# A change to a kernel

A Trainium2 kernel in raw Bass. Each change is traced through the code before it is run; then its result is given, and at the end why.

## The inputs

From the reference program:

~~~python
kernel_name = 'mk_flamingo_gated_d2_seqx_r4_f7f0a2'
~~~

The reference program's inputs, by name, type and shape:

~~~text
x: float32 [8, 256, 256]
ctx_1024: float32 [8, 120, 256]
mask_Bx1x1xS2_ff0: float32 [8, 1, 1, 120]
g_xattn: float32 [2]
g_ffn: float32 [2]
L0_xattn_Wq: float32 [256, 256]
L0_xattn_bq: float32 [256]
L0_xattn_Wk: float32 [256, 256]
L0_xattn_bk: float32 [256]
L0_xattn_Wv: float32 [256, 256]
L0_xattn_bv: float32 [256]
L0_xattn_Wo: float32 [256, 256]
L0_xattn_bo: float32 [256]
L0_ffn_router_w: float32 [256, 8]
L0_ffn_w_gate: float32 [8, 256, 688]
L0_ffn_w_up: float32 [8, 256, 688]
L0_ffn_w_down: float32 [8, 688, 256]
L1_xattn_Wq: float32 [256, 256]
L1_xattn_bq: float32 [256]
L1_xattn_Wk: float32 [256, 256]
L1_xattn_bk: float32 [256]
L1_xattn_Wv: float32 [256, 256]
L1_xattn_bv: float32 [256]
L1_xattn_Wo: float32 [256, 256]
L1_xattn_bo: float32 [256]
L1_ffn_router_w: float32 [8, 256]
L1_ffn_w1_all: float32 [8, 256, 256]
L1_ffn_w2_all: float32 [8, 256, 256]
~~~

## The kernel

This version passes the check below. Parts that the changes do not touch are left out, as marked.

~~~python
from contextlib import ExitStack
import concourse.bass as bass
from concourse import mybir
F32 = mybir.dt.float32
BF16 = mybir.dt.bfloat16
I32 = mybir.dt.int32
U32 = mybir.dt.uint32
ALU = mybir.AluOpType
ACT = mybir.ActivationFunctionType
X = mybir.AxisListType.X
P = 128
NEG = -1000000000.0
def need(eng, sem, value):
    if not isinstance(value, int) or value > 0:
        eng.wait_ge(sem, value)
def apart(eng, passed, *waits):
    for sem, v in waits:
        need(eng, sem, v)
    if any(not isinstance(v, int) for _, v in waits):
        eng.sem_inc(passed, 1)
def flamingo_kernel(nc, x, ctx_rows, mask, g_xattn, g_ffn, attn_w, attn_b, router_w, experts, out):
    NB, S, D = x.shape
    K = ctx_rows.shape[1]
    H = 16
    DH = D // H
    HP = P // DH
    KT = D // P
    NT = NB * S // P
    QT = S // P
    NU = NT
    Q4 = 32
    NE = router_w[0].shape[1]
    TOPK = 2
    HID = [experts[0][0].shape[2], experts[1][0].shape[2]]
    KD = [-(-h // P) for h in HID]
    ROWS = NT * P * TOPK
    EARLY = 5
    N1 = -(-(EARLY * NT * P // NB * TOPK - NE * (P - 1)) // P)
    HALF = P // 2
    most = {x: min(NE, (ROWS // P - x) * P // (HALF + 1)) for x in range(ROWS // P - NE + 1, ROWS // P + 1)}
    FULL = min(f for f in range(ROWS // P) if all(2 * max(x - f, 0) + n <= NE for x, n in most.items()))
    BLOCKS = FULL + NE
    NSEG = NE + 1
    F2 = FULL - N1
    LIST2 = 36
    REGION = NT * P + P
    DX = D + 2
    UPW = [2 * HID[0], HID[1]]
    EW = [KT * UPW[l] + KD[l] * D for l in range(2)]
    U3 = 3
    RING = 12
    NSEM = 6
    UX = (U3, RING)
    assert BLOCKS % RING == 0 and RING % NSEM == 0 and U3 < NSEM
    assert QT == 2 and KT == 2 and N1 < BLOCKS
    xs_dram = nc.dram_tensor("xs_dram", [NE * REGION + P, DX], F32, kind="Internal").ap()
    ys_dram = nc.dram_tensor("ys_dram", [ROWS + BLOCKS * P, D], F32, kind="Internal").ap()
    es = ExitStack()
    with es:
        def sb(name, shape, dt=F32):
            return es.enter_context(nc.sbuf_tensor(name, shape, dt))
        def sem(name):
            return es.enter_context(nc.semaphore(name))
# ... lines 64 to 150 left out
        spare = sb("spare", [P, BLOCKS])
        xid = sb("xid", [P, RING])
        dest_i = sb("dest_i", [P, RING], I32)
# ... lines 154 to 192 left out
        ps = es.enter_context(nc.psum_tensor("ps", [P, 8, 512], F32))
# ... lines 194 to 224 left out
        p_s = sem("scores_psum")
        p_m = sem("maxT_psum")
        p_e = sem("shifted_scores_psum")
        p_pv = [sem(f"ctx_psum_half{h}") for h in range(2)]
        p_o = sem("o_psum")
        p_x2, p_lg, p_rk = (sem(n) for n in ("xn2T_psum", "logits_psum", "rank_psum"))
        a_k, a_xnT, a_q, a_ctx = (sem(n) for n in ("k_sb_ready", "xn1T_ready", "q_ready", "ctxT_ready"))
# ... lines 232 to 263 left out
        d_xid = sem("block_tokens_read")
        g_dest = sem("block_rows_ready")
        block = es.enter_context(nc.Block())
        BANK_C = ((0, 1), (5, 7))
        BANK_K = (((4, 5), (7, 7)), ((4, 2), (0, 1)))
        def value_rows(b):
            return v_early[0:K, b, :, :, :] if b < 2 else v_late[0:K, b - 2, :, :, :]
        BANK_V = (6, 7, 5)
        def out_psum(G):
            return ps[:, (5, 2)[G // NU], 0:D] if G % NU == NU - 1 else ps[:, 1, 0:D]
        def x2_psum(G):
            if G % NU == NU - 1:
                return ps[:, 5, KT * P:2 * KT * P] if G < NU else ps[:, 2, 0:KT * P]
            return ps[:, 6, 0:KT * P]
        LAST_LOGITS = ((7, 6, 3), (5, 5, 5))
        def rank_psum(B, n):
            return ps[:, 3, n * NE:(n + 1) * NE]
        FILL_V = {0: 2, 1: 3, 4: 4, 5: 5, 6: 6, 7: 7}
        BY_V = 3
        def at(u):
            return u // 2, u % 2 == 0, u // 2 + 1 < NB
        def run_blocks(l, step):
            for j in range(BLOCKS):
                step(j, j % U3, j == 0, j == BLOCKS - 1)
        J0 = (0, BLOCKS)
        def loads(l, j):
            n = [sum(1 if i < FULL else 2 for i in range(j % NSEM, z, NSEM)) for z in (BLOCKS, j + 1)]
            return n[0] * l + n[1]
        def stored(l, j):
            return D_y[j % NSEM], 16 * (BLOCKS // NSEM * l + j // NSEM + 1)
        def block_x(l, j):
            return (xg, xg_ring)[l][:, j % UX[l], :]
        def block_y(l, j):
            return (y_sb, y_ring)[l][:, j % UX[l], :]
        def scattered(B, t):
            return D_sc[B % NB][t], 32 * (B // NB + 1)
        UP = [[(0, 0, 344), (1, HID[0], 344), (2, 344, 344), (3, HID[0] + 344, 344)], [(0, 0, HID[1])]]
        REST = HID[0] - (KD[0] - 1) * P
        LAST_K = HALF + REST
        DOWN = [[(c, c * P, P if c < KD[0] - 1 else LAST_K) for c in range(KD[0])],
                [(c, c * P, P) for c in range(KD[1])]]
        assert KD == [6, 2] and REST <= HALF and HID[1] == KD[1] * P
        WS0 = (4, BLOCKS)
        def by_weights(l, j):
            return WS0[l] <= j < FULL
        def by_tokens(l, j):
            return len([i for i in range(j) if not by_weights(l, i)])
        OLD0 = by_tokens(0, BLOCKS)
        act_w = share[:, 0:KD[0] * P]
        stage_gate = w_att[:, 0:2, :, :].rearrange("p a k n -> p (a k n)").rearrange("p (k n) -> p k n", k=KT)
# ... lines 314 to 316 left out
        def set_bank(j, n):
            return 3 * ((j - WS0[0]) % 2) + n
        def load_expert(eng, l, e, pace):
            loaded = L_last if l == 0 and e == NE - 1 else L_exp
# ... lines 321 to 337 left out
        SP_PADS = (NE // 2, NE // 2 + 1)
        PAD_AT = (4, 6)
        def write_pad(eng, e):
            row = eng.value_load(pad_i[0:1, e:e + 1], min_val=0, max_val=NE * REGION - P)
            eng.dma_start(xs_dram[bass.ds(row, P), :], zrow).then_inc(D_pad, 16)
        @block.sync
        def _(sp):
            xv = x.rearrange("b (t p) d -> p (b t) d", p=P)
            def load_att(l, i, s):
                sp.dma_start(w_att[:, i, :, :], attn_w[l][i].rearrange("(k p) n -> p k n", p=P)).then_inc(s, 16)
            def load_wo(l):
                for m in range(2):
                    sp.dma_start(w_att[64 * m:64 * m + 64, 3, :, :],
                                 attn_w[l][3][P * m:P * m + P, :].rearrange("(h r) n -> r h n", h=2)).then_inc(L_wo, 16)
            def load_ctx(h):
                sp.dma_start(ctx_sb[0:K, 4 * h:4 * h + 4, :],
                             ctx_rows[4 * h:4 * h + 4, :, :].rearrange("b k d -> k b d")).then_inc(L_ctx[h], 16)
# ... lines 355 to 372 left out
            for l in range(2):
                for e in range(NE - 1 if l == 0 else NE):
# ... lines 375 to 377 left out
                    def pace(i):
                        if i % 2 == 0:
                            sp.wait_ge(p_o, NU * l + min(2 * e + 1 + i // 2, NU - 3))
                        else:
                            sp.wait_ge(p_s, NU * l + min(2 * e + 3 + i // 2, NU - 1))
                    load_expert(sp, l, e, pace)
                def load_block(j):
                    J, U = J0[l] + j, UX[l]
# ... lines 386 to 457 left out
        def _(g):
# ... lines 459 to 481 left out
            def ramp(t, n, step, base, per):
                return g.iota(t, pattern=[[step, n]], base=base, channel_multiplier=per,
                              allow_small_or_imprecise_dtypes=True)
            def late_consts():
# ... lines 486 to 498 left out
                ramp(tokid[:], NT, TOPK * P, 0, TOPK).then_inc(C_g, 1)
                ramp(spare[:], BLOCKS, P, ROWS, 1).then_inc(C_g, 1)
                ramp(rest_no[:], F2, 1, 0, 0).then_inc(C_g, 1)
                g.memset(seg_row[:, NE:NSEG], float(NE * REGION)).then_inc(C_g, 1)
# ... lines 503 to 505 left out
            def part_consts():
                g.tensor_copy(ident_b[:], ident[:]).then_inc(C_sel, 1)
                g.tensor_copy(sel_sum[:], sel[:]).then_inc(C_sum, 1)
                for n in range(4):
                    for part in range(1, 3):
                        g.wait_ge(C_sum, 2 * n + part)
                        g.affine_select(out=sel_sum[:], in_=sel_sum[:], compare_op=ALU.not_equal, fill=-1.0,
                                        base=-Q4 * n - 4 * part, pattern=[[-1, 4]], channel_multiplier=1).then_inc(C_sum, 1)
                g.wait_ge(C_sum, 9)
                g.tensor_copy(sel_rows[:, :, :], sel_sum[:, :].unsqueeze(2).to_broadcast([P, 4, K])).then_inc(C_sel, 1)
            def rstd(mv, ve, out_, nm, ready, s_ve, s_pw, v_, s_out):
                g.tensor_scalar(nm, mv[0], -1.0, None, ALU.mult).then_inc(s_ve, 1)
                g.tensor_scalar(ve, mv[1], 1e-5, None, ALU.add).then_inc(s_ve, 1)
                g.wait_ge(s_ve, 2 * v_)
                g.tensor_tensor(out_, ve, ready, ALU.pow).then_inc(s_pw, 1)
                g.wait_ge(s_pw, v_)
                g.tensor_tensor(nm, nm, out_, ALU.mult).then_inc(s_out, 1)
            def ln1_rstd(B):
                f = B % 2
                g.wait_ge(d_mv1, 2 * B + 2)
                need(g, a_xn1, B - 1)
                rstd((mv1[:, f, :, 0], mv1[:, f, :, 1]), ve1[:, f, :], rstd1[:, f, :], nm1[:, f, :], mhalf[:],
                     g_ve1, g_pw1, B + 1, g_rs1)
            def ln2_rstd(G):
                qt = G % 2
                g.wait_ge(d_mv2, G + 1)
                need(g, a_xn2, G - 1)
                rstd((mv2[:, qt, 0:1], mv2[:, qt, 1:2]), ve2[:, qt:qt + 1], rstd2[:, qt:qt + 1], nm2[:, qt:qt + 1],
                     mhalf[:, 0:1], g_ve2, g_pw2, G + 1, g_rs2)
            def scatter_rows(B, t, k):
                s = (NU * (B // NB) + 2 * (B % NB)) % 6
                g.indirect_dma_start(xs_dram, bass.IndirectOffsetOnAxis(ap=slot_now[:, B % 2, t, k:k + 1], axis=0),
                                     xn2[:, s + t, :], None).then_inc(scattered(B, t)[0], 16)
            def token_numbers(B):
                b = B % NB
                s = (NU * (B // NB) + 2 * b) % 6
                g.wait_ge(d_e0, B + 1)
                g.tensor_copy(xn2[:, s:s + 2, D], tokid[:, 2 * b:2 * b + 2]).then_inc(g_id, 1)
                g.wait_ge(g_id, B + 1)
                g.wait_ge(d_slot, B + 1)
            def add_results(b, k):
                g.wait_ge(a_wy, 2 * (b - BY_V) + k + 1)
                if k:
                    g.wait_ge(g_sum, 2 * (b - BY_V) + 1)
                g.tensor_tensor(x_sb[:, 2 * b:2 * b + 2, :], x_sb[:, 2 * b:2 * b + 2, :], yg[:, b, :, k, :],
                                ALU.add).then_inc(g_sum, 1)
            def store_block(l, j):
                J = J0[l] + j
                w = J % RING
                g.wait_ge(d_xid, J + 1)
                if j >= NSEM:
                    g.wait_ge(*stored(l, j - NSEM))
                g.tensor_scalar(dest_i[:, w:w + 1], xid[:, w:w + 1], spare[:, j:j + 1], None, ALU.min).then_inc(g_dest, 1)
                g.wait_ge(g_dest, J + 1)
                g.wait_ge(e_y, J + 1)
                g.indirect_dma_start(ys_dram, bass.IndirectOffsetOnAxis(ap=dest_i[:, w:w + 1], axis=0),
                                     block_y(l, j), None).then_inc(stored(l, j)[0], 16)
            for l in range(2):
                if l == 1:
                    g.memset(v_late[:, :, :, 1, :], 1.0).then_inc(C_vz, 1)
                ln1_rstd(NB * l)
                if l == 0:
                    part_consts()
                ln1_rstd(NB * l + 1)
                if l == 0:
                    late_consts()
                for u in range(NU):
                    b, even, nxt = at(u)
                    B, G = NB * l + b, NU * l + u
                    if even:
                        if b >= 3:
                            token_numbers(B - 3)
                            scatter_rows(B - 3, 0, 0)
                        if l == 1 and BY_V <= b + 2 < NB:
                            add_results(b + 2, 1)
                        if b >= 3:
                            g.wait_ge(p_e, G + 1)
                            scatter_rows(B - 3, 0, 1)
                        if u == NU - 2:
                            g.wait_ge(p_o, G)
                            scatter_rows(B - 3, 1, 0)
                        if u > 0:
                            ln2_rstd(G - 1)
                        if b + 2 < NB:
                            ln1_rstd(B + 2)
                    else:
                        if b >= 3:
                            scatter_rows(B - 3, 1, 0 if u < NU - 1 else 1)
                        if l == 1 and BY_V <= b + 3 < NB:
                            add_results(b + 3, 0)
                        if b >= 3 and u < NU - 1:
                            g.wait_ge(p_e, G + 1)
                            scatter_rows(B - 3, 1, 1)
                        ln2_rstd(G - 1)
                B5, B6, B7 = (NB * l + NB - n for n in (3, 2, 1))
                def up_done(j, n):
                    g.wait_ge(b_up, 4 * j + n if l == 0 else 4 * BLOCKS + j + 1)
                token_numbers(B5)
                scatter_rows(B5, 0, 0)
                up_done(0, 2)
                scatter_rows(B5, 0, 1)
                ln2_rstd(NU * l + NU - 1)
                for h in range(2):
                    g.wait_ge(p_pv[h], NU * (l + 1))
                g.memset(zrow, 0.0).then_inc(g_z, 1)
                g.wait_ge(g_z, 2 * l + 1)
                g.memset(zrow[:, D:D + 1], 1000000.0).then_inc(g_z, 1)
                up_done(1, 1)
                scatter_rows(B5, 1, 0)
                if l == 0:
                    up_done(2, 1)
                    scatter_rows(B5, 1, 1)
                    store_block(l, 0)
                    token_numbers(B6)
                    for n in range(4):
                        up_done(2 + n, 3)
                        scatter_rows(B6, n // 2, n % 2)
                        store_block(l, 1 + n)
                    token_numbers(B7)
                    for n in range(4):
                        up_done(6 + n, 3)
                        scatter_rows(B7, n // 2, n % 2)
                        store_block(l, 5 + n)
                    for j in range(9, BLOCKS):
                        store_block(l, j)
                else:
                    scatter_rows(B5, 1, 1)
                    token_numbers(B6)
                    for n in range(4):
                        scatter_rows(B6, n // 2, n % 2)
                    token_numbers(B7)
                    for n in range(4):
                        scatter_rows(B7, n // 2, n % 2)
                    for j in range(BLOCKS):
                        store_block(l, j)
        @block.scalar
        def _(a):
            q_b, k_b, v_b, o_b = attn_b[0]
            a.dma_start(bk[:, 0, :], k_b).then_inc(L_qk, 16)
            a.dma_start(bq[:, 0, :], q_b).then_inc(L_qk, 16)
            a.dma_start(gates[:, 0:2], g_xattn.unsqueeze(0).to_broadcast([P, 2])).then_inc(L_gates, 16)
            a.dma_start(gates[:, 2:4], g_ffn.unsqueeze(0).to_broadcast([P, 2])).then_inc(L_gates, 16)
            a.wait_ge(C_mf, 1)
            for g in range(4):
                a.dma_start(mask_f[Q4 * g:Q4 * g + 3, :, :], mask.unsqueeze(0).to_broadcast([3, NB, K])).then_inc(L_mask, 16)
            a.dma_start(mask_col[0:K, :], mask.rearrange("b k -> k b"), allow_slow_non_contiguous=True).then_inc(L_mcol, 16)
            a.wait_ge(C_id, 2)
            a.activation(first_act[:, :], ident[:, 0:1], ACT.Identity, scale=ident[:, 0:1])
            for l in range(2):
                def ctx_evac(h):
                    for k in range(KT):
                        a.wait_ge(p_ctx, 4 * l + 2 * h + k + 1)
                        a.copy(ctxT[:, k, 4 * h:4 * h + 4, :].rearrange("p b n -> p (b n)"),
                               ps[:, BANK_C[h][k], 0:4 * K]).then_inc(a_ctx, 1)
                def k_evac(h, m):
                    a.wait_ge(p_k, 4 * l + 2 * h + m + 1)
                    a.activation(kT_all[:, 4 * h:4 * h + 4, m, :], ps[:, BANK_K[l][h][m], 0:4 * K].rearrange("p (b n) -> p b n", b=4),
                                 ACT.Identity, bias=bk[:, l, m:m + 1]).then_inc(a_k, 1)
                def ln1_apply(B):
                    b, f = B % NB, B % 2
                    a.wait_ge(g_rs1, B + 1)
                    need(a, p_xnT, B)
                    for t in range(2):
                        i = a.activation(xn1[:, t, :], x_sb[:, 2 * b + t, :], ACT.Identity, bias=nm1[:, f, t:t + 1],
                                         scale=rstd1[:, f, t:t + 1])
                    i.then_inc(a_xn1, 1)
                def xnT_evac(B, bank):
                    a.wait_ge(p_xnT, B + 1)
                    need(a, p_q, 2 * B)
                    a.copy(xn1T[:, :, :], ps[:, bank, :].rearrange("p (k n) -> p k n", k=KT)).then_inc(a_xnT, 1)
                def q_evac(B, banks):
                    need(a, p_e, 2 * B - 2)
                    a.wait_ge(C_q, l + 1)
                    for m in range(KT):
                        a.wait_ge(p_q, 2 * B + m + 1)
                        for e in range(2):
                            i = a.activation(qT[:, B % 2, m, e, :], ps[:, banks[m], 0:S], ACT.Identity,
                                             bias=bq4[:, l, m, e:e + 1], scale=qs[:, e:e + 1])
                    i.then_inc(a_q, 1)
                def max_evac(G):
                    a.wait_ge(p_m, G + 1)
                    need(a, p_e, G)
                    a.copy(mT, ps[:, 0, 0:P]).then_inc(a_m, 1)
                def exp(G, h):
                    a.wait_ge(p_e, G + 1)
                    need(a, p_pv[h], G)
                    src = ps[0:K, 4 + 2 * h:6 + 2 * h, :]
                    dst = probs[0:K, h, :, :, :].rearrange("p g j q -> p g (j q)")
                    b = G % NU // 2
                    if l == 0:
                        a.activation(dst, src, ACT.Exp, bias=mask_col[0:K, b:b + 1]).then_inc(a_e[h], 1)
                    else:
                        a.activation(dst, src, ACT.Exp).then_inc(a_e[h], 1)
                def ln2_apply(G):
                    qt = G % 2
                    a.wait_ge(g_rs2, G + 1)
                    need(a, p_x2, G - 5)
                    if G // 2 >= 3:
                        a.wait_ge(*scattered(G // 2 - 3, qt))
                    a.activation(xn2[:, G % 6, 0:D], x_sb[:, G % NU, :], ACT.Identity, bias=nm2[:, qt:qt + 1],
                                 scale=rstd2[:, qt:qt + 1]).then_inc(a_xn2, 1)
                def x2_evac(G):
                    a.wait_ge(p_x2, G + 1)
                    need(a, p_lg, G)
                    a.copy((xn2T_last if G % NU >= NU - 2 else xn2T)[:, :, :],
                           x2_psum(G).rearrange("p (k n) -> p k n", k=KT)).then_inc(a_x2, 1)
                def weigh(b, k):
                    a.wait_ge(D_gl[b], 16)
                    a.wait_ge(C_v, 8)
                    for t in range(2):
                        i = a.activation(yg[:, b, t, k, :], yg[:, b, t, k, :], ACT.Copy, scale=wcomb[:, 2 * b + t, k:k + 1])
                    i.then_inc(a_wy, 1)
# ... lines 718 to 745 left out
                for u in range(NU):
                    b, even, nxt = at(u)
                    B, G = B0 + b, G0 + u
# ... lines 749 to 771 left out
                def last_pad(n):
                    a.wait_ge(d_pad, l + 1)
                    a.wait_ge(g_z, 2 * l + 2)
                    write_pad(a, SP_PADS[l] + n)
                def top_exp():
                    a.wait_ge(d_top, l + 1)
                    a.activation(top8[:, :, :], top8[:, :, :], ACT.Exp).then_inc(f_exp, 1)
                def stage_weights(j, part, off):
                    src = w_all[:, bass.ds(off - EW[0], KT * UPW[0])].rearrange("p (k g n) -> p k g n", k=KT, g=2)
                    first = j == WS0[0]
                    if part == 0:
                        a.wait_ge(*((p_o, NU) if first else (b_up, 4 * (j - 1) + 1)))
                        a.copy(stage_gate[:, :, :], src[:, :, 0, 0:4 * P]).then_inc(a_stage, 1)
                    if part == 1:
                        a.wait_ge(*((p_o, NU) if first else (b_up, 4 * (j - 1) + 2)))
                        a.copy(stage_up[:, :, :], src[:, :, 1, 0:4 * P]).then_inc(a_stage, 1)
                    if part == 2:
                        a.wait_ge(*((p_lg, NU) if first else (b_up, 4 * (j - 1) + 4)))
                        for k in range(KT):
                            end = stage_end[:, k, :]
                            a.copy(end.rearrange("p (g n) -> p g n", g=3)[:, 0:3:2, :], src[:, k, :, 4 * P:5 * P])
                            i = a.copy(end[:, P:2 * P].rearrange("p (g n) -> p g n", g=2)[:, :, 0:REST], src[:, k, :, 5 * P:5 * P + REST])
                        i.then_inc(a_stage, 1)
                def stage_offset(j):
                    if j == N1:
                        a.wait_ge(d_l2, 17)
                    return a.value_load(woff_i[0:1, j:j + 1], min_val=EW[0], max_val=NE * EW[0])
                def gates_by_weights(j):
                    more = j + 1 < FULL
                    if more:
                        off = stage_offset(j + 1)
                    a.wait_ge(b_up, 4 * j + 1)
                    a.wait_ge(e_h, 2 * j - 1)
                    a.activation(act_w[:, 0:4 * P], ps[:, set_bank(j, 0), :], ACT.Silu).then_inc(e_act, 1)
                    if more:
                        stage_weights(j + 1, 0, off)
                        stage_weights(j + 1, 1, off)
                    a.wait_ge(b_up, 4 * j + 4)
                    a.wait_ge(e_h, 2 * j)
                    if j == WS0[0]:
                        a.wait_ge(b_hT, 2 * by_tokens(0, j))
                    a.activation(act_w[:, 4 * P:5 * P], ps[:, set_bank(j, 2), 0:P], ACT.Silu)
                    a.activation(act_w[HALF:LAST_K, 5 * P:6 * P], ps[0:REST, set_bank(j, 2), P:2 * P],
                                 ACT.Silu).then_inc(e_act, 1)
                    if more:
                        stage_weights(j + 1, 2, off)
                def gates_by_tokens(j):
                    for q in range(2):
                        a.wait_ge(b_up, 4 * j + 2 * q + 1)
                        need(a, e_h, 2 * j - 1 + q)
                        a.activation(act_sb[:, 344 * q:344 * q + 344], ps[:, 2 * q, 0:344], ACT.Silu).then_inc(e_act, 1)
                    if j < 2:
                        x2_evac(G1 - 1 + j)
                    a.wait_ge(b_hT, 2 * by_tokens(0, j) + 1)
                    need(a, b_y, j)
                    a.copy(hT[:, 0:4, :], ps[:, 4, 0:4 * P].rearrange("p (c n) -> p c n", c=4)).then_inc(e_hT, 1)
                def blk0(j, u, first, last):
                    if by_weights(0, j):
                        gates_by_weights(j)
                    else:
                        gates_by_tokens(j)
                    if j + 1 == WS0[0]:
                        off = stage_offset(j + 1)
                        for part in range(3):
                            stage_weights(j + 1, part, off)
                    if first:
                        ln2_apply(G1)
                    if 0 <= j - PAD_AT[0] < NE - SP_PADS[0]:
                        last_pad(j - PAD_AT[0])
                    if last:
                        top_exp()
                def hT_evac(j):
                    a.wait_ge(b_hT, 2 * OLD0 + by_tokens(1, j) + 1)
                    need(a, b_y, BLOCKS + j - 1)
                    a.copy(hT[:, KD[1] * (j % 2):KD[1] * (j % 2) + KD[1], :],
                           ps[:, 4, 0:HID[1]].rearrange("p (c n) -> p c n", c=KD[1])).then_inc(e_hT, 1)
                def y_evac(j):
                    a.wait_ge(b_y, BLOCKS + j + 1)
                    if j >= RING:
                        a.wait_ge(*stored(1, j - RING))
                    a.copy(block_y(1, j), ps[:, 6, 0:D]).then_inc(e_y, 1)
                def blk1(j, u, first, last):
                    a.wait_ge(b_up, 4 * BLOCKS + j + 1)
                    a.wait_ge(e_h, 2 * BLOCKS + j - 1)
                    a.activation(act_pair[:, j % 2, :], ps[:, j % 2, 0:HID[1]], ACT.Relu).then_inc(e_act, 1)
                    if j >= 1:
                        hT_evac(j - 1)
                    if j >= 2:
                        y_evac(j - 2)
# ... lines 861 to 876 left out
        def _(v):
            v.memset(mask_f, 0.0).then_inc(C_mf, 1)
            v.memset(cumb[:], 0.0)
            def first_consts():
                v.wait_ge(C_g, 9)
                v.tensor_reduce(emask[:, :], hmask[:, :].rearrange("p (g e) -> p e g", e=2), X, ALU.add).then_inc(C_e, 1)
                v.tensor_reduce(mk[:, 0:1], sel[:, 0:3], X, ALU.add).then_inc(C_e, 1)
                v.tensor_reduce(mk[:, 1:2], sel[:, 1:3], X, ALU.add).then_inc(C_e, 1)
                v.wait_ge(C_e, 1)
                v.tensor_scalar(qs[:, :], emask[:, :], 0.25, None, ALU.mult).then_inc(C_qs, 1)
                v.wait_ge(C_qs, 1)
            def query_bias(l):
                v.wait_ge(*((L_qk, 32) if l == 0 else (L_small1, 48)))
                v.tensor_tensor(bq4[:, l, :, :], bq[:, l, :].unsqueeze(2).to_broadcast([P, KT, 2]),
                                qs[:, :].unsqueeze(1).to_broadcast([P, KT, 2]), ALU.mult).then_inc(C_q, 1)
# ... lines 892 to 906 left out
            def split_bias(l):
                v.tensor_scalar(bo[:, :], bo[:, :], mk[:, 0:1], -0.25, ALU.mult, ALU.mult).then_inc(d_bo, 1)
                v.wait_ge(d_bo, 5 * l + 1)
                for part in range(1, 3):
                    v.tensor_copy(bo_rows[:, :], bo[:, :]).then_inc(d_bo, 1)
                    v.wait_ge(d_bo, 5 * l + 2 * part)
                    v.scalar_tensor_tensor(out=bo[:, :], in0=bo_rows[:, :], scalar=mk[:, 1:2] if part == 1 else sel[:, 2:3],
                                           in1=bo[:, :], op0=ALU.mult, op1=ALU.add).then_inc(d_bo, 1)
                    v.wait_ge(d_bo, 5 * l + 2 * part + 1)
                v.tensor_copy(bo_rows[:, :], bo[:, :]).then_inc(C_bo, 1)
            for l in range(2):
                def ln1_stats(B):
                    b, f = B % NB, B % 2
                    if B < 3 or B == 4:
                        v.wait_ge(L_x[min(B, 3)], 16)
                    need(v, a_xn1, B - 1)
                    for t in range(2):
                        v.bn_stats(st1[:, f, t, :], x_sb[:, 2 * b + t, :]).then_inc(d_st1, 1)
                    for t in range(2):
                        v.wait_ge(d_st1, 2 * B + t + 1)
                        v.bn_aggr(mv1[:, f, t, :], st1[:, f, t, :]).then_inc(d_mv1, 1)
                def combine(L, b):
                    v.wait_ge(D_gl[b], 16 * (L + 1))
                    for k in range(TOPK):
                        for t in range(2):
                            if k:
                                v.wait_ge(d_c1, 2 * (BY_V * L + b) + t + 1)
                            xt = x_sb[:, 2 * b + t, :]
                            v.scalar_tensor_tensor(out=xt, in0=yg[:, b, t, k, :], scalar=wcomb[:, 2 * b + t, k:k + 1],
                                                   in1=xt, op0=ALU.mult, op1=ALU.add).then_inc(d_comb if k else d_c1, 1)
                def values(B, bank):
                    b = B % NB
                    v.wait_ge(p_v, B + 1)
                    v.wait_ge(*((L_vr, 16) if l == 0 else (L_b1, 32)))
                    v.tensor_tensor(value_rows(b)[:, :, 0:3:2, :], ps[0:K, bank, 0:D].rearrange("p (g s d) -> p g s d", s=2, d=DH),
                                    bv[0:K, :].rearrange("p (g s d) -> p g s d", s=2, d=DH), ALU.add).then_inc(d_v, 1)
                def row_max(G, h):
                    v.wait_ge(p_s, G + 1)
                    need(v, d_part, 2 * G)
                    need(v, p_m, G)
                    v.tensor_reduce(m_part[:, 2 * h:2 * h + 2, 0:4],
                                    ps[:, 2 * h:2 * h + 2, 0:4 * K].rearrange("p g (j k) -> p g j k", j=4), X,
                                    ALU.max).then_inc(d_max[h], 1)
                def split_max(G):
                    for h in range(2):
                        v.wait_ge(d_max[h], G + 1)
                    v.tensor_tensor(m_part[:, :, 4:8], m_part[:, :, 0:4], m_part_hi[:, :, 0:4], ALU.subtract).then_inc(d_part, 1)
                    v.wait_ge(d_part, 2 * G + 1)
                    v.tensor_tensor(m_part[:, :, 8:12], m_part[:, :, 4:8], m_part_hi[:, :, 4:8], ALU.subtract).then_inc(d_part, 1)
# ... lines 956 to 970 left out
                def residual(G):
                    qt = G % 2
                    v.wait_ge(p_o, G + 1)
                    xt = x_sb[:, G % NU, :]
                    v.scalar_tensor_tensor(out=xt, in0=out_psum(G), scalar=tg[:, l:l + 1], in1=xt,
                                           op0=ALU.mult, op1=ALU.add).then_inc(d_o, 1)
                    v.wait_ge(d_o, G + 1)
                    v.bn_stats(st2[:, qt, :], xt).then_inc(d_st2, 1)
                    v.wait_ge(d_st2, G + 1)
                    need(v, a_xn2, G - 1)
                    v.bn_aggr(mv2[:, qt, :], st2[:, qt, :]).then_inc(d_mv2, 1)
                def logits_copy(G, bank):
                    v.wait_ge(p_lg, G + 1)
                    need(v, d_mask, G // 2)
                    v.tensor_copy(logits[:, G % 2, :], ps[:, bank, 2 * P:2 * P + NE]).then_inc(d_lg, 1)
                def route1(B):
# ... lines 987 to 996 left out
                    s = (NU * l + 2 * b) % 6
                    v.tensor_scalar(xn2[:, s:s + 2, D + 1], idx8[:, :, 0], 1.0, None, ALU.add).then_inc(d_e0, 1)
                    v.wait_ge(d_r1, 7 * B + 6)
                    oh = onehot[:, :, :, :]
# ... lines 1001 to 1007 left out
                def rank_read(B):
                    b = B % NB
                    v.wait_ge(p_rk, B + 1)
                    if b == EARLY - 1 or b == NB - 1:
                        v.tensor_copy((cnt_early if b < NB - 1 else cnt)[:, :], rank_psum(B, 2)).then_inc(d_cnt, 1)
                    v.tensor_tensor(rk[:, :, :], ps[:, 3, 0:2 * NE].rearrange("p (t e) -> p t e", t=2),
                                    eR[:, :].unsqueeze(1).to_broadcast([P, 2, NE]), ALU.add).then_inc(d_rk, 1)
# ... lines 1015 to 1028 left out
                def route2(B):
                    rank_read(B)
                    slots(B)
                def list_full(part):
                    F = 14 * l
                    if part == 0:
# ... lines 1035 to 1050 left out
                        v.wait_ge(d_l1, F + 6)
                        v.scalar_tensor_tensor(out=used[:, :], in0=full_u, scalar=0.0, in1=full_n, op0=ALU.max, op1=ALU.min).then_inc(d_l1, 1)
                    if part == 1:
                        v.wait_ge(d_l1, F + 7)
# ... lines 1055 to 1064 left out
                        v.scalar_tensor_tensor(out=xrow_i[:, 0:N1], in0=be[:, 0:N1], scalar=float(REGION), in1=full_t,
                                               op0=ALU.mult, op1=ALU.add).then_inc(d_l1, 1)
                        v.tensor_scalar(woff_i[:, 0:N1], be[:, 0:N1], float(EW[l]), None, ALU.mult).then_inc(d_l1, 1)
                def x_evac(j):
                    J, rows = J0[l] + j, block_x(l, j)
                    w = J % RING
                    v.wait_ge(b_x, J + 1)
                    if j == 0:
                        v.wait_ge(d_l1, 14 * (l + 1))
                    need(v, g_dest, J - RING + 1)
                    v.scalar_tensor_tensor(out=xid[:, w:w + 1], in0=rows[:, D + 1:D + 2], scalar=be[:, j:j + 1],
                                           in1=rows[:, D:D + 1], op0=ALU.not_equal, op1=ALU.add).then_inc(d_xid, 1)
                    need(v, b_up, 4 * j if l == 0 else 4 * BLOCKS + j)
                    v.tensor_copy(xgT[:, :, :], ps[:, 2 if j == 0 else 7, 0:KT * P].rearrange("p (k n) -> p k n", k=KT)).then_inc(e_x, 1)
# ... lines 1079 to 1103 left out
                if l == 0:
                    v.wait_ge(L_mcol, 16)
                    v.tensor_scalar(mask_col[0:K, :], mask_col[0:K, :], NEG, None, ALU.mult).then_inc(C_v, 2)
                    values(B0 + 1, 4)
                else:
                    values(B0 + 6, 4)
                    values(B0 + 7, 5)
                for u in range(NU):
                    b, even, nxt = at(u)
                    B, G = B0 + b, G0 + u
# ... lines 1114 to 1152 left out
                def list_rest(part):
                    F = LIST2 * l
# ... lines 1155 to 1175 left out
                    if part == 2:
                        v.wait_ge(d_l2, F + 6)
                        v.tensor_scalar(rest_u, rest_at[:, 0:NE], -1.0, float(F2), ALU.mult, ALU.add).then_inc(d_l2, 1)
                        v.wait_ge(d_l2, F + 7)
                        v.scalar_tensor_tensor(out=used2, in0=rest_u, scalar=0.0, in1=rest_len, op0=ALU.max, op1=ALU.min).then_inc(d_l2, 1)
                        v.wait_ge(d_l2, F + 8)
                        v.scalar_tensor_tensor(out=seg_off[:, 1:NSEG + 1], in0=rest_at, scalar=-float(P), in1=seg_row[:, :],
                                               op0=ALU.mult, op1=ALU.add).then_inc(d_l2, 1)
                    if part == 3:
                        v.wait_ge(d_l2, F + 9)
                        v.tensor_scalar(rest_j, rest_no[:, :], rest_at[:, NE:NSEG], None, ALU.min).then_inc(d_l2, 1)
                        v.wait_ge(d_l2, F + 10)
                        v.tensor_tensor(cmp, rest_j.unsqueeze(2).to_broadcast([P, F2, NSEG]),
# ... lines 1189 to 1198 left out
                    if part == 5:
# ... lines 1200 to 1203 left out
                        v.tensor_scalar(woff_i[:, N1:FULL], be[:, N1:FULL], float(NE), float(EW[l]),
                                        ALU.min, ALU.mult).then_inc(d_l2, 1)
                        v.wait_ge(d_l2, F + 17)
                        v.scalar_tensor_tensor(out=seg_half[:, 0:NE], in0=used2, scalar=float(P), in1=seg_row[:, 0:NE],
# ... lines 1208 to 1233 left out
                    if part == 9:
                        v.wait_ge(d_l2, F + 27)
                        v.tensor_scalar(j_h, rest_no[:, 0:NE], rest_at[:, NE:NSEG], None, ALU.min).then_inc(d_l2, 1)
                        v.wait_ge(d_l2, F + 28)
                        v.tensor_tensor(cmp_h, j_h.unsqueeze(2).to_broadcast([P, NE, NSEG]),
# ... lines 1239 to 1241 left out
                    if part == 10:
# ... lines 1243 to 1245 left out
                        v.tensor_scalar(woff_i[:, FULL:BLOCKS], be[:, FULL:BLOCKS], float(NE), float(EW[l]),
                                        ALU.min, ALU.mult).then_inc(d_l2, 1)
                        v.wait_ge(d_l2, F + 32)
                        v.tensor_tensor(cmp_h, cmp_h, rest_d.unsqueeze(1).to_broadcast([P, NE, NSEG]), ALU.mult).then_inc(d_l2, 1)
                    if part == 11:
# ... lines 1251 to 1255 left out
                        v.wait_ge(d_l2, F + 35)
                        v.tensor_scalar(be[HALF:P, FULL:BLOCKS], iota8[HALF:P, :], 1.0, None, ALU.add).then_inc(d_l2, 1)
                def top_shift():
                    v.wait_ge(d_r1, 7 * NB * (l + 1))
                    v.tensor_copy(zsum[:, :], top8[:, :, 0]).then_inc(d_tm, 1)
                    v.wait_ge(d_tm, l + 1)
                    v.tensor_tensor(top8[:, :, :], top8[:, :, :], zsum[:, :].unsqueeze(2).to_broadcast([P, NT, 8]),
                                    ALU.subtract).then_inc(d_top, 1)
                def top_weights():
# ... lines 1265 to 1272 left out
                    v.wait_ge(C_v, 2 + 6 * l + 4)
                    v.tensor_scalar(zsum[:, :], zsum[:, :], tg[:, 2 + l:3 + l], None, ALU.mult).then_inc(C_v, 1)
                    v.wait_ge(C_v, 2 + 6 * l + 5)
                    v.tensor_tensor(wcomb[:, :, :], top8[:, :, 0:TOPK], zsum[:, :].unsqueeze(2).to_broadcast([P, NT, TOPK]),
                                    ALU.mult).then_inc(C_v, 1)
                    v.wait_ge(C_v, 2 + 6 * l + 6)
                def y_evac(j):
                    v.wait_ge(b_y, j + 1)
                    if j >= U3:
                        v.wait_ge(*stored(0, j - U3))
                    if j == 0:
                        v.wait_ge(d_c, NU)
                    v.tensor_copy(block_y(0, j), ps[:, 6, 0:D]).then_inc(e_y, 1)
                G1, B1 = G0 + NU - 1, B0 + NB - 1
                def counts_done():
                    v.wait_ge(d_cnt, 2 * l + 2)
                    v.tensor_tensor(pad_i[:, :], cnt[:, :], eR[:, :], ALU.add).then_inc(d_pad, 1)
                    v.wait_ge(d_cum, 2 * NB * (l + 1))
                    v.memset(cumb[:], 0.0)
# ... lines 1292 to 1329 left out
                def next_x(j):
                    if j + 1 == N1:
                        v.wait_ge(d_l2, 17)
                    if j + 1 == FULL:
                        v.wait_ge(d_l2, LIST2)
                    x_evac(j + 1)
# ... lines 1336 to 1379 left out
                def blk1(j, u, first, last):
                    if not last:
                        if j + 1 == N1:
                            v.wait_ge(d_l2, LIST2 + 17)
                        if j + 1 == FULL:
                            v.wait_ge(d_l2, 2 * LIST2)
                        x_evac(j + 1)
                    v.wait_ge(e_act, 2 * BLOCKS + j + 1)
                    v.wait_ge(b_hT, 2 * OLD0 + j - 1)
                    v.tensor_tensor(h_pair[:, j % 2, :], act_pair[:, j % 2, :], act_pair[:, j % 2, :], ALU.mult).then_inc(e_h, 1)
                    beside1(j)
# ... lines 1391 to 1396 left out
        def _(t):
            t.wait_ge(C_id, 2)
            for l in range(2):
                def ctx_t(h):
                    t.wait_ge(L_ctx[h], 16 * l + 16)
                    for k in range(KT):
                        for b in range(4 * h, 4 * h + 4):
                            i = t.transpose(ps[:, BANK_C[h][k], (b % 4) * K:(b % 4 + 1) * K], ctx_sb[0:K, b, k * P:(k + 1) * P],
                                            ident[0:K, 0:K])
                        i.then_inc(p_ctx, 1)
                def k_proj(h, m):
                    t.wait_ge(a_ctx, 4 * l + 2 * h + 2)
                    for k in range(KT):
                        i = t.matmul(ps[:, BANK_K[l][h][m], 0:4 * K], w_att[:, 1, k, m * P:(m + 1) * P],
                                     ctxT[:, k, 4 * h:4 * h + 4, :].rearrange("p b n -> p (b n)"),
                                     start=(k == 0), stop=(k == KT - 1))
                    i.then_inc(p_k, 1)
                def v_proj(B, bank):
                    b = B % NB
                    t.wait_ge(a_ctx, 4 * l + 2 * (b // 4) + 2)
                    for k in range(KT):
                        i = t.matmul(ps[0:K, bank, 0:D], ctxT[:, k, b, :], w_att[:, 2, k, :], start=(k == 0), stop=(k == KT - 1))
                    i.then_inc(p_v, 1)
                def x_t(B, bank):
                    t.wait_ge(a_xn1, B + 1)
                    for k in range(KT):
                        for q in range(QT):
                            i = t.transpose(ps[:, bank, k * S + q * P:k * S + (q + 1) * P], xn1[:, q, k * P:(k + 1) * P], ident[:, :])
                    i.then_inc(p_xnT, 1)
                def q_proj(B, m, bank):
                    t.wait_ge(a_xnT, B + 1)
                    for k in range(KT):
                        i = t.matmul(ps[:, bank, 0:S], w_att[:, 0, k, m * P:(m + 1) * P], xn1T[:, k, :],
                                     start=(k == 0), stop=(k == KT - 1))
                    i.then_inc(p_q, 1)
                def scores(G):
# ... lines 1433 to 1440 left out
                    for j in range(4):
                        for g in range(4):
                            rows = slice(Q4 * g, Q4 * g + Q4)
                            i = t.matmul(ps[:, g, j * K:(j + 1) * K], qT[rows, f, j // 2, j % 2, qt * P:(qt + 1) * P],
                                         kT_all[rows, b, j // 2, :], start=(l == 1), stop=(l == 1 or j == 3))
                    i.then_inc(p_s, 1)
                def shifted(G):
                    b, qt, f = G % NU // 2, G % 2, G // 2 % 2
                    t.wait_ge(a_m, G + 1)
                    for m in range(KT):
# ... lines 1451 to 1454 left out
                        for j in (2 * m, 2 * m + 1):
                            for g in range(4):
                                rows = slice(Q4 * g, Q4 * g + Q4)
                                i = t.matmul(ps[0:K, 4 + g, j * P:(j + 1) * P], sel_rows[rows, j, :], mT[rows, :],
                                             start=False, stop=(j % 2 == 1))
                    i.then_inc(p_e, 1)
                def max_t(G):
                    for h in range(2):
                        t.wait_ge(d_max[h], G + 1)
                    t.wait_ge(d_part, 2 * G + 2)
                    t.matmul(ps[:, 0, 0:P], m_hi, ident_b[:, :], start=True, stop=True).then_inc(p_m, 1)
# ... lines 1466 to 1478 left out
                def out_proj(G):
                    t.wait_ge(d_c, G + 1)
                    for k in range(KT):
                        t.matmul(out_psum(G), cT[:, G % 2, k, :], w_att[:, 3, k, :], start=(k == 0), stop=False)
                    t.matmul(out_psum(G), ones[:, :], bo_rows[:, :], start=False, stop=True).then_inc(p_o, 1)
                def x2_t(G):
                    t.wait_ge(a_xn2, G + 1)
                    need(t, a_x2, G)
                    for k in range(KT):
                        i = t.transpose(x2_psum(G)[:, k * P:(k + 1) * P], xn2[:, G % 6, k * P:(k + 1) * P], ident[:, :])
                    i.then_inc(p_x2, 1)
                def route(G, bank):
                    t.wait_ge(a_x2, G + 1)
                    xT = xn2T_last if G % NU >= NU - 2 else xn2T
                    for k in range(KT):
                        i = t.matmul(ps[:, bank, 2 * P:2 * P + NE], xT[:, k, :], wr[:, l, k, :], start=(k == 0), stop=(k == KT - 1))
                    i.then_inc(p_lg, 1)
# ... lines 1496 to 1508 left out
                def block_t(j):
                    t.wait_ge(L_xg[j % NSEM], 16 * loads(l, j))
                    need(t, e_x, J0[l] + j)
                    for k in range(KT):
                        i = t.transpose(ps[:, 2 if j == 0 else 7, k * P:(k + 1) * P], block_x(l, j)[:, k * P:(k + 1) * P], ident[:, :])
                    i.then_inc(b_x, 1)
                def idle_products(n, bank):
                    for _ in range(n):
                        t.matmul(ps[:, bank, 0:4 * K], ident_b[:, :], sel_rows[:, :, :].rearrange("p j k -> p (j k)"),
                                 start=True, stop=True)
                B0, G0 = NB * l, NU * l
                if l == 0:
                    def first_products(n):
                        for _ in range(n):
                            t.matmul(ps[:, 7, 0:2 * P].rearrange("p (j n) -> p j n", j=2), ident[:, :],
                                     ident[:, :].unsqueeze(1).to_broadcast([P, 2, P]), start=True, stop=True)
# ... lines 1525 to 1579 left out
                for u in range(NU):
                    b, even, nxt = at(u)
                    B, G = B0 + b, G0 + u
                    if u + 1 < NU:
# ... lines 1584 to 1586 left out
                        if u >= 4:
                            t.wait_ge(d_lg, G - 3)
                        t.wait_ge(a_xnT, min(B + 2, B0 + NB))
                        if even and b >= 3:
                            t.wait_ge(d_rk, B - 2)
# ... lines 1592 to 1656 left out
                OTHERS = -(-(EARLY * NT * P // NB * (TOPK - 1) - (NE - 1) * (P - 1)) // P)
                def last_ranks(B):
                    t.wait_ge(d_rk, B)
                    ranks(B)
                def up(j, off):
                    t.wait_ge(e_x, J0[l] + j + 1)
                    for n, (bank, col, w) in enumerate(UP[l]):
                        if l == 0:
# ... lines 1665 to 1681 left out
                def up_by_weights(j):
# ... lines 1683 to 1685 left out
                    def chunk(n, at_, stage, c):
                        for k in range(KT):
                            i = t.matmul(ps[:, set_bank(j, n), at_ * P:(at_ + 1) * P], stage[:, k, c * P:(c + 1) * P], xgT[:, k, :],
                                         start=(k == 0), stop=(k == KT - 1))
                        return i
                    t.wait_ge(a_stage, 3 * (j - WS0[0]) + 1)
                    for c in range(4):
                        i = chunk(0, c, stage_gate, c)
                    i.then_inc(b_up, 1)
                    t.wait_ge(a_stage, 3 * (j - WS0[0]) + 2)
                    for c in range(4):
                        i = chunk(1, c, stage_up, c)
                    i.then_inc(b_up, 1)
                    t.wait_ge(a_stage, 3 * (j - WS0[0]) + 3)
                    chunk(2, 0, stage_end, 0)
                    chunk(2, 1, stage_end, 1).then_inc(b_up, 1)
# ... lines 1702 to 1718 left out
                def h_t1(j):
                    t.wait_ge(e_h, 2 * BLOCKS + j + 1)
                    t.wait_ge(e_hT, OLD0 + by_tokens(1, j))
                    for c in range(KD[1]):
                        i = t.transpose(ps[:, 4, c * P:(c + 1) * P], h_pair[:, j % 2, c * P:(c + 1) * P], ident[:, :])
                    i.then_inc(b_hT, 1)
                def down(j, off):
                    if by_weights(l, j):
                        t.wait_ge(e_h, 2 * j + 2 if l == 0 else 2 * BLOCKS + j + 1)
# ... lines 1728 to 1745 left out
                def weights(j):
                    if j == N1:
                        t.wait_ge(d_l2, LIST2 * l + 17)
                    if j == FULL:
                        t.wait_ge(d_l2, LIST2 * (l + 1))
                    return t.value_load(woff_i[0:1, j:j + 1], min_val=EW[l], max_val=NE * EW[l])
# ... lines 1752 to 1812 left out
def kernel(**inputs):
# ... lines 1814 to 1818 left out
    def dram(name, a):
        a = np.ascontiguousarray(a)
        arrays[name] = a
        return nc.dram_tensor(name, a.shape, mybir.dt.from_np(a.dtype), kind="ExternalInput").ap()
    I = {k: np.asarray(v) for k, v in inputs.items()}
# ... lines 1824 to 1835 left out
    out = nc.dram_tensor("out", x.shape, F32, kind="ExternalOutput").ap()
# ... lines 1837 to 1841 left out
~~~

## The check

Each version is built for the chip and then run in the instruction-level simulator with its race detector on. The run must end, and the outputs must be finite and agree with the reference within bounds. A version can fail by a data race, a semaphore race, a deadlock, NaN or inf, wrong values, a read of memory that it has not written, or a refusal by the build. The simulator fills memory that was never written with NaN and refuses most reads of bytes that still belong to an earlier tile.

## Change 1, to the kernel above

~~~diff
--- before.py
+++ after.py
@@ -286,6 +286,7 @@
             for j in range(BLOCKS):
                 step(j, j % U3, j == 0, j == BLOCKS - 1)
         J0 = (0, BLOCKS)
+        LEAD = [7] * 8 + [6] * 3 + [5] * 3 + [4] * 3 + [3] * 3 + [2]
         def loads(l, j):
             n = [sum(1 if i < FULL else 2 for i in range(j % NSEM, z, NSEM)) for z in (BLOCKS, j + 1)]
             return n[0] * l + n[1]
@@ -549,17 +550,23 @@
                     g.wait_ge(g_sum, 2 * (b - BY_V) + 1)
                 g.tensor_tensor(x_sb[:, 2 * b:2 * b + 2, :], x_sb[:, 2 * b:2 * b + 2, :], yg[:, b, :, k, :],
                                 ALU.add).then_inc(g_sum, 1)
-            def store_block(l, j):
+            def store_rows(l, j):
                 J = J0[l] + j
                 w = J % RING
                 g.wait_ge(d_xid, J + 1)
+                g.tensor_scalar(dest_i[:, w:w + 1], xid[:, w:w + 1], spare[:, j:j + 1], None, ALU.min).then_inc(g_dest, 1)
+            def store_result(l, j):
+                J = J0[l] + j
+                w = J % RING
+                g.wait_ge(g_dest, J + 1)
                 if j >= NSEM:
                     g.wait_ge(*stored(l, j - NSEM))
-                g.tensor_scalar(dest_i[:, w:w + 1], xid[:, w:w + 1], spare[:, j:j + 1], None, ALU.min).then_inc(g_dest, 1)
-                g.wait_ge(g_dest, J + 1)
                 g.wait_ge(e_y, J + 1)
                 g.indirect_dma_start(ys_dram, bass.IndirectOffsetOnAxis(ap=dest_i[:, w:w + 1], axis=0),
                                      block_y(l, j), None).then_inc(stored(l, j)[0], 16)
+            def store_block(l, j):
+                store_rows(l, j)
+                store_result(l, j)
             for l in range(2):
                 if l == 1:
                     g.memset(v_late[:, :, :, 1, :], 1.0).then_inc(C_vz, 1)
@@ -589,12 +596,14 @@
                         if b + 2 < NB:
                             ln1_rstd(B + 2)
                     else:
-                        if b >= 3:
-                            scatter_rows(B - 3, 1, 0 if u < NU - 1 else 1)
                         if l == 1 and BY_V <= b + 3 < NB:
                             add_results(b + 3, 0)
-                        if b >= 3 and u < NU - 1:
-                            g.wait_ge(p_e, G + 1)
+                        if u == NU - 1:
+                            scatter_rows(B - 3, 1, 1)
+                        elif b >= 3:
+                            g.wait_ge(p_s, G + 2)
+                            scatter_rows(B - 3, 1, 0)
+                            g.wait_ge(p_o, G)
                             scatter_rows(B - 3, 1, 1)
                         ln2_rstd(G - 1)
                 B5, B6, B7 = (NB * l + NB - n for n in (3, 2, 1))
@@ -626,18 +635,30 @@
                         up_done(6 + n, 3)
                         scatter_rows(B7, n // 2, n % 2)
                         store_block(l, 5 + n)
+                    store_rows(l, 9)
                     for j in range(9, BLOCKS):
-                        store_block(l, j)
+                        if j + 1 < BLOCKS:
+                            store_rows(l, j + 1)
+                        store_result(l, j)
                 else:
+                    store_rows(l, 0)
                     scatter_rows(B5, 1, 1)
                     token_numbers(B6)
                     for n in range(4):
                         scatter_rows(B6, n // 2, n % 2)
+                        if n < 3:
+                            store_rows(l, 1 + n)
                     token_numbers(B7)
+                    store_result(l, 0)
                     for n in range(4):
+                        store_rows(l, 4 + n)
                         scatter_rows(B7, n // 2, n % 2)
-                    for j in range(BLOCKS):
-                        store_block(l, j)
+                    rows = 8
+                    for j in range(1, BLOCKS):
+                        while rows < min(BLOCKS, j + 1 + LEAD[min(j, len(LEAD) - 1)]):
+                            store_rows(l, rows)
+                            rows += 1
+                        store_result(l, j)
         @block.scalar
         def _(a):
             q_b, k_b, v_b, o_b = attn_b[0]
@@ -830,10 +851,10 @@
                         gates_by_weights(j)
                     else:
                         gates_by_tokens(j)
-                    if j + 1 == WS0[0]:
-                        off = stage_offset(j + 1)
+                    if j + 2 == WS0[0]:
+                        off = stage_offset(j + 2)
                         for part in range(3):
-                            stage_weights(j + 1, part, off)
+                            stage_weights(j + 2, part, off)
                     if first:
                         ln2_apply(G1)
                     if 0 <= j - PAD_AT[0] < NE - SP_PADS[0]:
~~~

### Trace

1. The diff, hunk by hunk.
 - `LEAD` is a new Python list of 8+3+3+3+3+1 = 21 entries.
 - `store_block` splits into `store_rows` (wait `d_xid`, write `dest_i`, inc `g_dest`) and `store_result` (waits `g_dest`, `stored`, `e_y`, then the scatter to `ys_dram`).
 - Odd attention units on GpSimd: `add_results` moves ahead of the scatters. Waits `p_s >= G+2` and `p_o >= G` replace `p_e >= G+1`.
 - Layer 0 tail: `store_rows` runs one block ahead from block 9.
 - Layer 1 tail: `store_rows` for 0 to 7 goes between the scatters, `store_result(1, 0)` after `token_numbers(B7)`, and the rest follows `LEAD`.
 - Scalar: the first staging (block 4) moves from the end of `blk0(3)` to the end of `blk0(2)`. It touches `stage_gate`, `stage_up`, `stage_end`, `a_stage`.

2. Constants. `NU = NT = 16`, `NB = 8`, `NE = 8`, `ROWS = 4096`. `N1 = ceil((2560 - 1016)/128) = 13`. For `FULL`, `most` is {32:0, 31:1, 30:3, 29:5, 28:7, 27 and below:8}; f = 28 gives 8, 7, 7, 7, 7, 8, while f = 27 gives 10 at x = 32. So `FULL = 28`, `BLOCKS = 36`, which 12 divides. These agree with the asserts.

3. Does `p_s >= G+2` close a cycle? It runs for odd u from 7 to 13. At u = 7 it asks for scores of unit 8, at u = 13 for unit 14. Query inputs of batch b+1 need `ln1_rstd(B+1)`, issued in the even unit of batch b-1. TensorE's prelude for the next scores waits `d_lg >= G-3`, thus only `ln2_rstd(G-4)`; `ln2_rstd(G-2)` was issued one unit earlier. `d_rk >= B-2` is older still. The scores body is partly left out, but the printed waits are met.

4. Does `p_o >= G` close a cycle? It asks for `out_proj(G-1)`. The following `ln2_rstd(G-1)` already needs `d_mv2`, which `residual(G-1)` raises only after `p_o >= G`. The wait is implied by the next one, so it adds no dependence except for the scatter between the two.

5. Are the scatter counts kept? For u = 7..13 odd, k = 0 and k = 1 both go out. At u = 14, `(B-3, 1, 0)` goes out and at u = 15 `(B-3, 1, 1)`. Each `scattered` semaphore still gains 32. `ln2_apply(G)` for the odd unit waits for it, and it also waits for `ln2_rstd(G)`, which GpSimd issues later, so the xn2 slot stays protected.

6. `add_results(b+3, 0)` now precedes the scatter. It needs `a_wy`. `ln2_apply` of older units needs scatters already issued, and `ln2_apply(G)` itself needs a later `ln2_rstd(G)`. The printed lines give no cycle.

7. Layer 0 tail. `store_rows(9)`, then for j = 9: rows 10, result 9; for j = 35: result only. Every block gets one row write, in order. The write for r = j+1 reuses slot r-12 = j-11, and `store_result(j-1)` has waited for `stored(j-7)`. The stores through j-7 are complete, so the slot is free.

8. Layer 1 start. Row 0 needs `x_evac(0)`, which `up_done(1, 1)` implies. Rows 1 to 3 interleave with B6, rows 4 to 7 with B7. Blocks below 13 come from the early list, and vector step r-1 produces `xid` of r. `x_evac(12)` needs `g_dest >= 37`, met by row 0. `beside1` is left out; the scatter of B5 is fully issued before rows 1 onward, so a slot rewrite for B7 is not held up.

9. Can `store_rows(r)` block on its own later result? r is at most j+7. Scalar's `y_evac(i)` waits for `stored(1, i-12)`, and at block r it stands near i = r-2, so it needs stores no later than r-14, below j. The rings have room and no cycle forms.

10. Slots at the layer change. Rows r = 0..11 of layer 1 reuse slots of layer 0 stores 24..35. The loop waited through store 29. For 30..35, GpSimd's `add_results` waits on `a_wy`, behind the gather of `ys_dram`, whose own waits are in a left-out line.

11. Slots inside layer 1. Loop j = 1 writes row 8; j = 5 writes up to row 12 (limit 5+1+7 = 13). Row 12 overwrites `dest_i[:, 0]`, the offsets of store 0, while `stored(1, 0)` is first awaited in `store_result(1, 6)`. Rows 13 and 14 at j = 6, 7 and rows 15, 16 at j = 9, 10 are alike; j = 12 writes row 17 over slot 5, and store 5 was awaited at j = 11. Does another chain order row 12? `x_evac(12)` asks only `g_dest`, and `y_evac(12)` comes later. No completion wait orders it. The remaining question is when the offsets are read. The Trainium skill's DMA page says that GpSimd's cores compute the descriptors in software before the engines move data, so offsets are consumed by an earlier Pool instruction than the row write. It does not say that a completion is needed before offsets are rewritten, and its GPSIMD page warns that consecutive Pool instructions are no barrier between cores. This place stays open and is the riskiest.

12. `xid` itself: row r is read before vector overwrites its slot, since `x_evac(r+12)` waits for `g_dest` of r. Closed. `block_y` reuse is still held by `stored(1, j-RING)`.

13. Early staging. `stage_offset(4)` is not 13, so no wait; `woff_i[0:13]` precedes `d_l1 = 14`, which `x_evac(0)` awaited, and `b_up` of block 2 implies it. `stage_gate` lies in `w_att[:, 0:2]`, whose readers are finished at `p_o >= 16`. `stage_end` waits for `p_lg >= 16`; the last `x2_evac` is issued at j = 1, ahead of the staging, so Scalar holds nothing the last logits need. `a_stage` increments keep their order 1, 2, 3.

14. Staged weights. The last expert loads under `L_last`; `OTHERS = ceil((1280 - 889)/128) = 4`. TensorE's wait for it is left out, so its order against the earlier staging cannot be read. Block 4 is an early one, and an actual read of expert 7 there is unlikely if the list runs in expert order, which is also left out.

15. Weighing. No wait cycle or wrong count appears. Two open places remain: `dest_i` rewritten without a completion wait, and staging before a possible `L_last` wait. Both would be data races, neither certain. The riskiest new access is the row 12 write of `dest_i[:, 0:1]`; what closes it is Pool issuing it after the scatter, whose offsets that queue consumes itself. The forecast leans narrowly to a pass.

Verdict before the run: it passes the check (chance of passing: 56 in 100).

### Result

The version failed with a data race.

~~~text
RaceCondition: Single-core race (core 0)
WRITE(dest_i) without proper synchronization with prior op READ(dest_i) that updates block_stored0 to 112, but this WRITE only waited on block_stored0 >= 96.
Prior Instruction I-2881 :  PL DMACopy out=[dt.float32@ys_dram_set:[[256, 8704], [1, 256]]] in=[dt.float32@w_all_set+16384:[[34304, 128], [1, 256]], dt.int32@dest_i_set:[[12, 128], [1, 1]], R[Pool_last_index_2879]] queue=qPoolDynamic mode=Copy oob_is_err=True cce_op=AluOpType.bypass single_packet=False ant_dge_precooked=False  update:S[block_stored0]+=16
Current Instruction I-2931 :  PL TensorScalarPtr wait:S[block_tokens_read]>=49 out=[dt.int32@dest_i_set:[[12, 128], [1, 1]]] in=[dt.float32@xid_set:[[12, 128], [1, 1]], dt.float32@spare_set+12:[[36, 128], [1, 1]]] op0=AluOpType.min reverse0=False op1=AluOpType.bypass reverse1=False apply_transpose=False is_tensor_scalar_addr=False is_scalar_tensor_tensor=False is_tensor_tensor_scan=False negate_second_output=False  update:S[block_rows_ready]++1
~~~

## Trying a fix

Step 11 found this place and left it open. The write waiting on `block_tokens_read` >= 49 is row 12 of layer 1; 112 is `stored(1, 0)`, 96 is store 30 of layer 0. `store_rows` lost its completion wait. Rows 13 to 16 slip alike.

~~~diff
--- before.py
+++ after.py
@@ -555,4 +555,6 @@
                 w = J % RING
                 g.wait_ge(d_xid, J + 1)
+                if j >= RING:
+                    g.wait_ge(*stored(l, j - RING))
                 g.tensor_scalar(dest_i[:, w:w + 1], xid[:, w:w + 1], spare[:, j:j + 1], None, ALU.min).then_inc(g_dest, 1)
             def store_result(l, j):
~~~

Each row write now waits for the store that last read its `dest_i` slot in that layer. That store is always issued earlier: row 12 is written before result 5 and needs only store 0, so no cycle forms. Rows 12 to 16 wait before store j-6 of the same semaphore is issued, so its counts stay exact. A second fault, such as slots at the layer change or the early staging, could still show, but the lead is kept. Chance of passing: 87 in 100.

The patched version passed the check.

The run confirms the cause: with the added wait the check passes. It did not run on a chip. This cures the fault and keeps `LEAD` whole; the price is that GpSimd may have to wait at rows 12 to 16 for an earlier store. Under `if j >= RING`, rows 0 to 11 get no such wait. In layer 1, rows 0 to 5 reuse the slots of layer 0 stores 24 to 29, which the layer 0 loop has awaited. The order of rows 6 to 11 after stores 30 to 35 likely rests on left-out gather waits.

## Why change 1 failed

The deciding rule, from the message, is that an indirect DMA's read of its offsets stays open until its completion increment. The passing kernel's `store_block` waited for `stored(l, j - NSEM)` before the write, 128 for block 12, which covers store 0 as well.

Harm on a chip is unclear. The Trainium skill's DMA page says that Q7 cores build the descriptors, and its GPSIMD page says that consecutive Pool instructions are no barrier between cores. Stores 1 to 4, with their `g_dest` and `e_y` waits, lie between the two.

The trace in hindsight. Step 11 had the pair and wrote "No completion wait orders it." It then assumed that "offsets are consumed by an earlier Pool instruction than the row write", and step 15 repeated this as the closing line. Its own citation, no barrier between cores, spoke against that: issue order on Pool was treated as completion.

The printed code gave the clue. The old `store_block` placed `g.wait_ge(*stored(l, j - NSEM))` ahead of the `dest_i` write, and the change moved it behind. Step 7 had applied that completion rule to layer 0, where it holds. At trip j of the layer 1 loop, stores up to j - 7 have been awaited, so reusing slot r - 12 is covered only while r <= j + 5. Step 11's "`x_evac(12)` asks only `g_dest`" omits `b_x` and `b_up`, neither a store completion.

The second suspicion, staging before a possible `L_last` wait, stands unchanged in the patched version, and the check reported nothing there.

To carry over. When the write of an indirect DMA's offset slot is moved ahead of a completion wait, compute for each trip which store last used the slot and whether its completion has been awaited by then, directly or through another engine's wait. Issue order on the same queue does not end that read for this checker.
